# A change to a kernel

A Trainium2 kernel in raw Bass. Each change is traced through the code before it is run; then its result is given, and at the end why.

## The inputs

The reference program's inputs, by name, type and shape:

~~~text
x: float32 [2, 48, 48, 768]
L0_conv_qkv_w: float32 [768, 2304]
L0_conv_qkv_b: float32 [2304]
L0_conv_proj_w: float32 [768, 768]
L0_conv_proj_b: float32 [768]
L0_conv_rel_pos_h: float32 [95, 64]
L0_conv_rel_pos_w: float32 [95, 64]
L1_conv_w1: float32 [2, 8, 96, 96]
L1_conv_b1: float32 [2, 8, 96]
L1_conv_w2: float32 [2, 8, 96, 96]
L1_conv_b2: float32 [2, 8, 96]
~~~

## The kernel

This version passes the check below. Parts that the changes do not touch are left out, as marked.

~~~python
from contextlib import ExitStack
import concourse.bass as bass
import numpy as np
from concourse import mybir
from concourse.alu_op_type import AluOpType as ALU
F32 = mybir.dt.float32
F32R = mybir.dt.float32r
ACT = mybir.ActivationFunctionType
AX_X = mybir.AxisListType.X
P = 128
B, H, W, C = 2, 48, 48, 768
S = H * W
CT = C // P
HEADS, D = 12, 64
PAIRS = HEADS // 2
NP = B * PAIRS
KT = S // P
KG = 3
GK = S // KG
KW = W // KG
KR = P // KW
GROUPS = 32
# ... lines 23 to 26 left out
QC = 5
ROWS = [10, 10, 10, 10, 8]
QN = [r * W for r in ROWS]
Q0 = [10 * W * c for c in range(QC)]
QMAX = QN[0]
TG = 384
# ... lines 33 to 35 left out
NB, BS = 8, 96
KWF = W // 2 + 1
RI = 2
def natural(ap):
    return ap.rearrange("p (j h w) -> p h j w", j=KG, w=KW)
def project(nc, x, qkv_w, qk_bias, qkv_b, ident_d, ind_d, indT_d, qF, qHL, kHL, vD):
    with ExitStack() as ctx:
        def sb(name, shape, dt=F32):
            return ctx.enter_context(nc.sbuf_tensor("project_" + name, shape, dt))
        def sem(name):
            return ctx.enter_context(nc.semaphore("project_" + name))
# ... lines 47 to 49 left out
        ident = sb("ident", [P, P])
# ... lines 51 to 61 left out
        gs = sb("group_std", [GROUPS, 1])
# ... lines 63 to 74 left out
        ps = [ctx.enter_context(nc.psum_tensor(f"project_ps{i}", [P, 512], F32)) for i in range(8)]
        consts = sem("consts")
# ... lines 77 to 111 left out
        with nc.Block() as block:
# ... lines 113 to 253 left out
            def _(dve):
                nc.vector.memset(epst[:], EPS).then_inc(eps_set, 1)
                dve.wait_ge(consts, 5 * 16)
                with dve.Fori(0, B) as b:
# ... lines 258 to 306 left out
                    for o in range(OT):
# ... lines 308 to 310 left out
                        for c in range(QC):
# ... lines 312 to 315 left out
                            src = row[:, n % 2, 0:QN[c]]
# ... lines 317 to 321 left out
                    for vh in range(NVH):
# ... lines 323 to 328 left out
                        for t in range(KT):
                            n = vh * KT + t
                            dve.wait_ge(v_product, b * (NVH * KT) + n + 1)
                            dve.wait_ge(v_stored[n % 2], (b * (NVH * KT // 2) + n // 2) * 16)
# ... lines 333 to 335 left out
NU = H
NRP = NU // RQ
def relpos(nc, rev_h, rev_w, qF, relH, relW):
    with ExitStack() as ctx:
        def sb(name, shape, dt=F32):
            return ctx.enter_context(nc.sbuf_tensor("relpos_" + name, shape, dt))
        def sem(name):
            return ctx.enter_context(nc.semaphore("relpos_" + name))
# ... lines 344 to 348 left out
        ps = [ctx.enter_context(nc.psum_tensor(f"relpos_ps{i}", [2 * H, 512], F32)) for i in range(8)]
# ... lines 350 to 361 left out
        with nc.Block() as block:
            @block.gpsimd
            def _(pool):
                nc.gpsimd.memset(tab[:], 0.0).then_inc(tab_zero, 1)
                nc.gpsimd.memset(diff[:], 0.0).then_inc(diff_zero, 1)
            @block.sync
            def _(sp):
# ... lines 369 to 389 left out
            def _(pe):
                pe.wait_ge(diff_set, H)
                with pe.Fori(0, B) as b:
                    pe.wait_ge(q_loaded, (b + 1) * 16)
                    for u in range(UB):
                        kind, r = u // NU, u % NU
# ... lines 396 to 399 left out
                        if kind == 0:
                            cols = q[:].rearrange("p o (h w) -> p o h w", w=W)[:, :, :, r]
                            win = tab[:, 1].rearrange("p r s -> p (r s)")[:, 2 * (W - 1 - r):2 * (W - 1 - r) + 2 * W]
                        else:
                            cols = q[:, :, r * W:(r + 1) * W]
                            win = diff[:, r].rearrange("p k s -> p (k s)")
                        nc.tensor.matmul(ps[u % 8][:, 0:N], win, cols, start=True, stop=True).then_inc(product, 1)
            def part_of(u, part):
                kind, r = u // NU, u % NU
                if kind == 0:
                    return w_hl[:, part].rearrange("p o (h w) -> p o h w", w=W)[:, :, :, r]
                return h_hl[:, r // RQ % 2, part, :, r % RQ * W:(r % RQ + 1) * W]
            @block.scalar
            def _(act):
                with act.Fori(0, B) as b:
                    for u in range(UB):
                        act.wait_ge(product, b * UB + u + 1)
                        if u == 0:
                            act.wait_ge(w_stored, b * 2 * 16)
                        if u >= NU and u % RQ == 0:
                            g = (u - NU) // RQ
                            act.wait_ge(h_stored[g % 2], b * (NRP * 16) + g // 2 * 32)
                        nc.scalar.activation(part_of(u, 0), ps[u % 8][:, 0:N].rearrange("p (o n) -> p o n", n=W),
                                             ACT.Copy).then_inc(hi_set, 1)
            @block.vector
            def _(dve):
                dve.wait_ge(tab_loaded, 4 * 16)
                dve.wait_ge(diff_zero, 1)
                for r in range(H):
                    for s in range(2):
                        rows = slice(s * D, (s + 1) * D)
                        ins = nc.vector.tensor_scalar(diff[rows, r, :, s], tab[rows, 0, H - 1 - r:2 * H - 1 - r, s],
                                                      tab[rows, 0, 2 * H - 2 - r, s:s + 1], None, ALU.subtract)
                    ins.then_inc(diff_set, 1)
                with dve.Fori(0, B) as b:
                    for u in range(UB):
# ... lines 436 to 541 stand in the diff
        v = sb("v", [P, KT, P])
# ... lines 543 to 578 stand in the diff
                                 (d[D:D + W, 1, cols], rw[0]),
# ... lines 580 to 587 stand in the diff
                rows = slice(s * D, (s + 1) * D)
                d = ks[s].bitcast(F32)
# ... lines 590 to 702 stand in the diff
                                                        prob[:, m % NPB, :, 0:QN[c]], ALU.add).then_inc(added, 2)
                            else:
# ... lines 705 to 713 stand in the diff
FR = KWF * RI
CH = C // 2
TPC = NTT // KG
def out_project(nc, x, proj_w, proj_b, row_dft_d, aHL, x1D, rowsD):
    with ExitStack() as ctx:
        def sb(name, shape, dt=F32):
            return ctx.enter_context(nc.sbuf_tensor("out_" + name, shape, dt))
        def sem(name):
            return ctx.enter_context(nc.semaphore("out_" + name))
        a = sb("attention", [P, KG, 2, CT, GK], F32R)
        wraw = sb("w_raw", [P, 2, CT, CH])
        wp = sb("w_split", [P, 2, CT, C], F32R)
# ... lines 726 to 731 left out
        psA = [ctx.enter_context(nc.psum_tensor(f"out_a{i}", [TT, 2, 512], F32)) for i in range(2)]
        psF = [ctx.enter_context(nc.psum_tensor(f"out_f{i}", [TR * FR, 2, 512], F32)) for i in range(2)]
        consts = sem("consts")
# ... lines 735 to 737 left out
        a_loaded = [sem(f"a_loaded{j}") for j in range(KG)]
# ... lines 739 to 750 left out
        with nc.Block() as block:
            @block.sync
            def _(sp):
# ... lines 754 to 756 left out
                sp.dma_start(pb[:], proj_b.rearrange("(a c) -> a c", a=1).broadcast_to([TT, C])).then_inc(consts, 16)
                sp.dma_start(dft[:], row_dft_d).then_inc(consts, 16)
# ... lines 759 to 772 left out
            def _(pool):
                pool.wait_ge(consts, 32)
                with pool.Fori(0, B) as b:
                    for t in range(NTT):
                        pool.wait_ge(x_loaded[t % 4], b * (NTT // 4 * 16) + (t // 4 + 1) * 16)
                        pool.wait_ge(x1_set, b * NTT + max(t - 1, 0))
                        nc.gpsimd.tensor_tensor(xb[:, t % 2], xin[:, t % 4], pb[:], ALU.add).then_inc(biased, 1)
            @block.tensor
            def _(pe):
                pe.wait_ge(consts, 32)
                pe.wait_ge(w_set, 2)
                with pe.Fori(0, B) as b:
                    def transform(t):
                        pe.wait_ge(x1_set, b * NTT + t + 1)
                        pe.wait_ge(f_set, b * NTT + max(t - 1, 0))
                        for i in range(2):
                            mm = nc.tensor.matmul(psF[t % 2][:, i, 0:CH], dft[:], x1[:, t % 2, i * CH:(i + 1) * CH],
                                                  start=True, stop=True)
                        mm.then_inc(transformed, 1)
                    for t in range(NTT):
# ... lines 793 to 796 left out
                        for i in range(2):
                            k = 0
                            for ap, wq in ((0, 0), (0, 1), (1, 0)):
                                for ct in range(CT):
                                    mm = nc.tensor.matmul(psA[t % 2][:, i, 0:CH], a[:, j, ap, ct, u * TT:(u + 1) * TT],
# ... lines 802 to 804 left out
                        mm.then_inc(projected, 1)
# ... lines 806 to 809 left out
            def _(dve):
                dve.wait_ge(w_loaded, 32)
                for i in range(2):
                    cols = slice(i * CH, (i + 1) * CH)
                    nc.vector.tensor_copy(wp[:, 0, :, cols], wraw[:, i]).then_inc(w_hi, 1)
                    dve.wait_ge(w_hi, i + 1)
                    nc.vector.tensor_tensor(wp[:, 1, :, cols], wraw[:, i], wp[:, 0, :, cols].bitcast(F32),
                                            ALU.subtract).then_inc(w_set, 1)
# ... lines 818 to 828 left out
            def _(act):
# ... lines 830 to 842 left out
NG = (KWF + 1) // 2
# ... lines 844 to 847 left out
BH = NB // 2
def spectrum(nc, w1_d, b1_d, w2_d, b2_d, col_dft_d, icol_dft_d, indb_d, indbT_d, rowsD, specD):
    with ExitStack() as ctx:
        def sb(name, shape, dt=F32):
            return ctx.enter_context(nc.sbuf_tensor("spec_" + name, shape, dt))
        def sem(name):
            return ctx.enter_context(nc.semaphore("spec_" + name))
# ... lines 855 to 881 left out
        ps = [ctx.enter_context(nc.psum_tensor(f"spec_ps{i}", [P, 512], F32)) for i in range(8)]
        consts = sem("consts")
# ... lines 884 to 944 left out
            def _(pool):
                with pool.Fori(0, B) as b:
                    for u in range(U3):
                        half, i = u // NG, u % NG
                        m = kws(i)
                        pool.wait_ge(g_re, b * U3 + u + 1)
                        pool.wait_ge(g_im, b * U3 + u + 1)
                        for k in range(m):
                            pool.dma_start(spec_view[b, 2 * i + k][:, :, half * CH:(half + 1) * CH],
                                           g[k * H:(k + 1) * H, u % 2]).then_inc(g_stored[u % 2], 16)
                for i in range(2):
                    pool.wait_ge(g_stored[i], B * 2 * KWF // 2 * 16)
# ... lines 957 to 1152 left out
def image(nc, irow_dft_d, x1D, specD, out):
    with ExitStack() as ctx:
        def sb(name, shape, dt=F32):
            return ctx.enter_context(nc.sbuf_tensor("image_" + name, shape, dt))
        def sem(name):
            return ctx.enter_context(nc.semaphore("image_" + name))
        NBUF = 4
# ... lines 1160 to 1163 left out
        ps = [ctx.enter_context(nc.psum_tensor(f"image_ps{i}", [TT, 2, 512], F32)) for i in range(4)]
        consts = sem("consts")
        loaded = [sem(f"loaded{i}") for i in range(NBUF)]
        transformed = sem("transformed")
        o_set = sem("o_set")
        stored = [sem(f"stored{i}") for i in range(NBUF)]
# ... lines 1170 to 1173 left out
        with nc.Block() as block:
            @block.sync
            def _(sp):
                sp.dma_start(dft[:], irow_dft_d).then_inc(consts, 16)
                with sp.Fori(0, NS) as g:
                    for i in range(NBUF):
                        sp.wait_ge(o_set, g * NBUF)
                        sp.dma_start(f[:, i], f_view[g * NBUF + i]).then_inc(loaded[i], 16)
                        sp.dma_start(x1[:, i], x_view[g * NBUF + i]).then_inc(loaded[i], 16)
            @block.tensor
            def _(pe):
                pe.wait_ge(consts, 16)
                with pe.Fori(0, NS) as g:
                    for i in range(NBUF):
                        pe.wait_ge(loaded[i], g * 32 + 32)
                        pe.wait_ge(o_set, g * NBUF)
                        for h in range(2):
                            mm = nc.tensor.matmul(ps[i][:, h, 0:CH], dft[:], f[:, i, h * CH:(h + 1) * CH],
                                                  start=True, stop=True)
                        mm.then_inc(transformed, 1)
            @block.vector
            def _(dve):
                with dve.Fori(0, NS) as g:
                    for i in range(NBUF):
                        dve.wait_ge(transformed, g * NBUF + i + 1)
                        dve.wait_ge(stored[i], g * 16)
                        nc.vector.tensor_tensor(o[:, i].rearrange("p (h c) -> p h c", h=2), ps[i][:, :, 0:CH],
                                                x1[:, i].rearrange("p (h c) -> p h c", h=2), ALU.add).then_inc(o_set, 1)
            @block.scalar
            def _(act):
                with act.Fori(0, NS) as g:
                    for i in range(NBUF):
                        act.wait_ge(o_set, g * NBUF + i + 1)
                        act.dma_start(o_view[g * NBUF + i], o[:, i]).then_inc(stored[i], 16)
                for i in range(NBUF):
                    act.wait_ge(stored[i], NS * 16)
def tables():
# ... lines 1211 to 1222 left out
    keys = np.arange(S).reshape(H, KG, KW).transpose(1, 0, 2).reshape(-1)
    kh, kw = keys // W, keys % W
    rows = (np.arange(H)[:, None] == kh).astype(f32)
    cols = (np.arange(W)[:, None] == kw).astype(f32)
    part = (np.arange(KW)[:, None] == kw % KW).astype(f32)
    t["hot_max"] = np.concatenate([rows, part])
    t["hot2"] = np.concatenate([cols, rows[:16]])
    t["hot3"] = np.concatenate([cols, rows[16:], rows[:-1], np.ones((1, S), f32)])
    c, s = cs(W, KWF, W)
    row = np.zeros((TR, W, TR, KWF, RI))
    irow = np.zeros((TR, KWF, RI, TR, W))
# ... lines 1234 to 1237 left out
    t["row_dft"] = (row.reshape(TT, TR * FR) / W ** 0.5).astype(f32)
    t["irow_dft"] = (irow.reshape(TR * FR, TT) / W ** 0.5).astype(f32)
# ... lines 1240 to 1243 left out
    icol = np.zeros((2, H, 3, 2, H))
    for k in range(2):
        icol[k, :, 0, k], icol[k, :, 1, k], icol[k, :, 2, k] = c, s, -s
    t["icol_dft"] = (icol.reshape(2 * H, 3, 2 * H) / H ** 0.5).astype(f32)
    return t
def build(nc, a, out):
    def scratch(name, shape):
        return nc.dram_tensor(name, shape, F32).ap()
    x = a["x"].rearrange("b h w c -> b (h w) c")
    qF = scratch("q_scratch", (NP, P, S))
    qHL = scratch("q_split_scratch", (NP, P, 2, S))
    kHL = scratch("k_split_scratch", (NP, P, 2, S))
# ... lines 1256 to 1269 stand in the diff
def kernel(**inputs):
    import concourse.bacc as bacc
    from concourse.bass_utils import run_bass_kernel_spmd
    i = {k: np.asarray(v) for k, v in inputs.items()}
    arrays = dict(
        x=i["x"], qkv_w=i["L0_conv_qkv_w"], qkv_b=i["L0_conv_qkv_b"],
        qk_bias=i["L0_conv_qkv_b"][:2 * C].reshape(2 * PAIRS, P).T,
        proj_w=i["L0_conv_proj_w"], proj_b=i["L0_conv_proj_b"],
        rev_h=i["L0_conv_rel_pos_h"][::-1].T, rev_w=i["L0_conv_rel_pos_w"][::-1].T,
        w1=i["L1_conv_w1"], b1=i["L1_conv_b1"].transpose(2, 1, 0),
        w2=i["L1_conv_w2"], b2=i["L1_conv_b2"].transpose(1, 0, 2).reshape(-1), **tables())
    arrays = {k: np.ascontiguousarray(v) for k, v in arrays.items()}
    nc = bacc.Bacc("TRN2", target_bir_lowering=False, num_devices=1)
    aps = {k: nc.dram_tensor(f"in_{k}", v.shape, F32, kind="ExternalInput").ap() for k, v in arrays.items()}
    out = nc.dram_tensor("out_image", (B, H, W, C), F32, kind="ExternalOutput").ap()
# ... lines 1285 to 1287 left out
~~~

## The check

Each version is built for the chip and then run in the instruction-level simulator with its race detector on. The run must end, and the outputs must be finite and agree with the reference within bounds. A version can fail by a data race, a semaphore race, a deadlock, NaN or inf, wrong values, a read of memory that it has not written, or a refusal by the build. The simulator fills memory that was never written with NaN and refuses most reads of bytes that still belong to an earlier tile.

## Change 1, to the kernel above

~~~diff
--- before.py
+++ after.py
@@ -436,106 +436,42 @@
                         dve.wait_ge(hi_set, b * UB + u + 1)
                         nc.vector.tensor_tensor(part_of(u, 1), ps[u % 8][:, 0:N].rearrange("p (o n) -> p o n", n=W),
                                                 part_of(u, 0).bitcast(F32), ALU.subtract).then_inc(lo_set, 1)
-def rowmax(nc, ident_d, onehot_max, qHL, kHL, relH, relW):
-    with ExitStack() as ctx:
-        def sb(name, shape, dt=F32):
-            return ctx.enter_context(nc.sbuf_tensor("rowmax_" + name, shape, dt))
-        def sem(name):
-            return ctx.enter_context(nc.semaphore("rowmax_" + name))
-        ident = sb("ident", [P, P])
-        hot = sb("hot", [P, S])
-        qs = [sb(f"q{s}", [P, KG, S], F32R) for s in range(2)]
-        ks = [sb(f"k{s}", [P, S], F32R) for s in range(2)]
-        part_max = sb("part_max", [P, 2, KT, KG])
-        mx = sb("max", [P, 2, KT])
-        neg = sb("negated", [KT, 2, P], F32R)
-        ps = [ctx.enter_context(nc.psum_tensor(f"rowmax_ps{i}", [P, 2, 512], F32)) for i in range(3)]
-        pt = ctx.enter_context(nc.psum_tensor("rowmax_pt", [KT, 512], F32))
-        consts = sem("consts")
-        hot_set = sem("hot_set")
-        loaded = [sem(f"loaded{s}") for s in range(2)]
-        scores = sem("scores")
-        reduced = sem("reduced")
-        max_set = sem("max_set")
-        turned = sem("turned")
-        neg_set = sem("neg_set")
-        stored = [sem(f"stored{s}") for s in range(2)]
-        UH = KT * KG
-        LOADS = 1 + 3 * KG
-        HN = GK // 2
-        with nc.Block() as block:
-            @block.sync
-            def _(sp):
-                sp.dma_start(ident[:], ident_d).then_inc(consts, 16)
-                sp.dma_start(hot[D:P], onehot_max).then_inc(consts, 16)
-                with sp.Fori(0, NP) as n:
-                    for s in range(2):
-                            sp.wait_ge(scores, n * (2 * UH))
-                            sp.dma_start(ks[s][0:D].bitcast(F32), kHL[n, s * D:(s + 1) * D, 0]).then_inc(loaded[s], 16)
-                            for j in range(KG):
-                                dst = qs[s].bitcast(F32)
-                                sp.dma_start(dst[0:D, j], qHL[n, s * D:(s + 1) * D, 0]).then_inc(loaded[s], 16)
-                                sp.dma_start(dst[D:D + H, j], relH[n, 0].rearrange("(k s) q -> k s q", s=2)[:, s]
-                                             ).then_inc(loaded[s], 16)
-                                sp.dma_start(dst[D + H:P, j], relW[n, 0].rearrange("(k s) q -> k s q", s=2)[
-                                    j * KW:(j + 1) * KW, s]).then_inc(loaded[s], 16)
-            @block.tensor
-            def _(pe):
-                pe.wait_ge(consts, 32)
-                pe.wait_ge(hot_set, 2)
-                with pe.Fori(0, NP) as n:
-                    for s in range(2):
-                        pe.wait_ge(loaded[s], (n + 1) * (LOADS * 16))
-                        for u in range(UH):
-                            t, j = u // KG, u % KG
-                            m = s * UH + u
-                            if m >= 3:
-                                pe.wait_ge(reduced, n * (2 * UH) + m - 2)
-                            else:
-                                pe.wait_ge(reduced, n * (2 * UH))
-                            for i in range(2):
-                                mm = nc.tensor.matmul(ps[m % 3][:, i, 0:HN], qs[s][:, j, t * P:(t + 1) * P],
-                                                      ks[s][:, j * GK + i * HN:j * GK + (i + 1) * HN],
-                                                      start=True, stop=True)
-                            mm.then_inc(scores, 1)
-                        pe.wait_ge(max_set, n * 2 + s + 1)
-                        pe.wait_ge(neg_set, n * 2 + s)
-                        nc.tensor.transpose(pt[:, 0:P], mx[:, s], ident[:]).then_inc(turned, 1)
-            @block.scalar
-            def _(act):
-                with act.Fori(0, NP) as n:
-                    for s in range(2):
-                            act.wait_ge(neg_set, n * 2 + s + 1)
-                            act.dma_start(relH[n, 1, 2 * (H - 1) + s].rearrange("(t p) -> t p", p=P),
-                                          neg[:, s].bitcast(F32)).then_inc(stored[s], 16)
-                for s in range(2):
-                    act.wait_ge(stored[s], NP * 16)
-            @block.vector
-            def _(dve):
-                dve.wait_ge(consts, 32)
-                for s in range(2):
-                    nc.vector.tensor_copy(ks[s][D:P], hot[D:P]).then_inc(hot_set, 1)
-                with dve.Fori(0, NP) as n:
-                    for s in range(2):
-                        for u in range(UH):
-                            m = s * UH + u
-                            dve.wait_ge(scores, n * (2 * UH) + m + 1)
-                            nc.vector.tensor_reduce(part_max[:, s, u // KG, u % KG:u % KG + 1], ps[m % 3][:, :, 0:HN],
-                                                    mybir.AxisListType.XY, ALU.max).then_inc(reduced, 1)
-                        dve.wait_ge(reduced, n * (2 * UH) + (s + 1) * UH)
-                        nc.vector.tensor_reduce(mx[:, s], part_max[:, s], AX_X, ALU.max).then_inc(max_set, 1)
-                        dve.wait_ge(turned, n * 2 + s + 1)
-                        dve.wait_ge(stored[s], n * 16)
-                        nc.vector.tensor_scalar(neg[:, s], pt[:, 0:P], -1.0, None, ALU.mult).then_inc(neg_set, 1)
 SLOTS = QC * KT
 NPB = 4
-def attend(nc, hot2_d, hot3_d, qHL, kHL, vD, relH, relW, aHL):
+NSB = 3
+UNITS = 2 * KT * KG
+UH = KT * KG
+PIECES = 4
+UP = UNITS // PIECES
+AHEAD = SLOTS - 9
+def units_of(m):
+    return range(-(-m * UNITS // AHEAD), min(-(-(m + 1) * UNITS // AHEAD), UNITS))
+def guests():
+    slots, done = [], 0
+    for m in range(SLOTS):
+        c, t = m // KT, m % KT
+        units = [("unit", u) for u in units_of(m)]
+        before, after = units[:1], units[1:]
+        if c >= 1 and t == 2:
+            after.append(("sum", c - 1))
+        for s in range(2):
+            if m >= 2 and (s + 1) * UH - 1 in units_of(m - 2):
+                after.append(("turn", s))
+        slots.append((before, after))
+    order = [g for before, after in slots for g in before + after] + [("sum", QC - 1)]
+    return slots, {g: i for i, g in enumerate(order)}
+GUESTS, GUEST_AT = guests()
+def guest_at(what, ahead):
+    return GUEST_AT[what] if ahead else what[1]
+NG = len(GUEST_AT)
+NG0 = UNITS + 2
+def attend(nc, ident_d, hot_max_d, hot2_d, hot3_d, qHL, kHL, vD, relH, relW, maxD, aHL):
     with ExitStack() as ctx:
         def sb(name, shape, dt=F32):
             return ctx.enter_context(nc.sbuf_tensor("attend_" + name, shape, dt))
         def sem(name):
             return ctx.enter_context(nc.semaphore("attend_" + name))
-        hot = sb("hot", [P, 2, S])
+        stage = sb("stage", [P, 2, S])
         qs = [sb(f"q{s}", [P, 3, S], F32R) for s in range(2)]
         ks = [sb(f"k{s}", [P, 2, S], F32R) for s in range(2)]
         k3 = sb("k_hot", [P, S], F32R)
@@ -543,36 +479,54 @@
         pe_ones = sb("ones", [P, D])
         prob = sb("prob", [P, NPB, 2, QMAX])
         acc = sb("prob_sum", [P, 2, 2, QMAX])
-        inv = sb("inverse", [P, QMAX])
+        o_raw = sb("o_raw", [P, QMAX])
         o32 = sb("o", [P, QMAX])
         ohl = sb("o_split", [P, 2, 2, QMAX], F32R)
-        psS = [ctx.enter_context(nc.psum_tensor(f"attend_s{i}", [P, 2, 512], F32)) for i in range(2)]
-        psO = [ctx.enter_context(nc.psum_tensor(f"attend_o{i}", [P, 512], F32)) for i in range(2)]
-        psL = ctx.enter_context(nc.psum_tensor("attend_l", [P, 512], F32))
+        qa = [sb(f"qa{i}", [P, KG, S // 2], F32R) for i in range(2)]
+        ka = sb("ka", [P, 2, S], F32R)
+        ident = sb("ident", [P, P])
+        part_max = sb("part_max", [P, 2, KT, KG])
+        mx = sb("max", [P, 2, KT])
+        neg = sb("negated", [KT, 2, P], F32R)
+        psS = [ctx.enter_context(nc.psum_tensor(f"attend_s{i}", [P, 512], F32)) for i in range(NSB)]
+        psO = ctx.enter_context(nc.psum_tensor("attend_sum", [P, 512], F32))
+        psG = [ctx.enter_context(nc.psum_tensor(f"attend_guest{i}", [P, 2, 512], F32)) for i in range(2)]
         hot_loaded = sem("hot_loaded")
         hot_set = sem("hot_set")
         ones_set = sem("ones_set")
         q_loaded = [sem(f"q_loaded{c}") for c in range(QC)]
         kv_loaded = [sem(f"kv_loaded{j}") for j in range(KG)]
+        max_loaded = [sem(f"max_loaded{i}") for i in range(2)]
+        qa_loaded = [sem(f"qa_loaded{i}") for i in range(2)]
+        ka_loaded = [sem(f"ka_loaded{s}") for s in range(2)]
         scores = sem("scores")
         exped = sem("exped")
         weighed = sem("weighed")
         added = sem("added")
+        unit_done = sem("unit_done")
         summed = sem("summed")
-        inv_set = sem("inv_set")
-        o_set = sem("o_set")
+        turned = sem("turned")
+        guest_read = sem("guest_read")
+        max_set = sem("max_set")
+        max_stored = [sem(f"max_stored{s}") for s in range(2)]
+        o_copied = sem("o_copied")
+        normalised = sem("normalised")
         ohi_set = sem("ohi_set")
         olo_set = sem("olo_set")
         stored = [sem(f"stored{i}") for i in range(2)]
-        QL, KL = 16, 7
+        QL, KL, QAL = 18, 7, 3 * KG
         TJ = KT // KG
+        HN = GK // 2
+        LAST = NP - 1
+        def head_rows(rel, n, a, s):
+            return rel[n, a].rearrange("(k s) q -> k s q", s=2)[:, s]
         def load_q(sp, n, c):
             cols = slice(Q0[c], Q0[c] + QN[c])
             for s in range(2):
                 rows = slice(s * D, (s + 1) * D)
                 d = qs[s].bitcast(F32)
-                rh = [relH[n, a].rearrange("(k s) q -> k s q", s=2)[:, s, cols] for a in range(2)]
-                rw = [relW[n, a].rearrange("(k s) q -> k s q", s=2)[:, s, cols] for a in range(2)]
+                rh = [head_rows(relH, n, a, s)[:, cols] for a in range(2)]
+                rw = [head_rows(relW, n, a, s)[:, cols] for a in range(2)]
                 for dst, src in ((d[0:D, 0, cols], qHL[n, rows, 0, cols]),
                                  (d[D:P, 0, cols], qHL[n, rows, 0, cols]),
                                  (d[0:D, 1, cols], qHL[n, rows, 1, cols]),
@@ -580,8 +534,13 @@
                                  (d[D + W:P, 1, cols], rh[0][0:16]),
                                  (d[0:W, 2, cols], rw[1]),
                                  (d[W:W + H - 16, 2, cols], rh[0][16:H]),
-                                 (d[W + H - 16:P, 2, cols], rh[1])):
+                                 (d[W + H - 16:P - 16, 2, cols], rh[1][0:32]),
+                                 (d[P - 16:P - 1, 2, cols], rh[1][32:H - 1])):
                     sp.dma_start(dst, src).then_inc(q_loaded[c], 16)
+        def load_max(sp, n, i):
+            cols = slice(0, Q0[QC - 1]) if i == 0 else slice(Q0[QC - 1], S)
+            for s in range(2):
+                sp.dma_start(qs[s].bitcast(F32)[P - 1:P, 2, cols], maxD[n, s:s + 1, cols]).then_inc(max_loaded[i], 16)
         def load_kv(sp, n, j):
             cols = slice(j * GK, (j + 1) * GK)
             for s in range(2):
@@ -590,113 +549,242 @@
                 for dst, part in ((d[0:D, 0, cols], 0), (d[D:P, 0, cols], 1), (d[0:D, 1, cols], 0)):
                     sp.dma_start(dst, kHL[n, rows, part, cols]).then_inc(kv_loaded[j], 16)
             sp.dma_start(v[:, j * TJ:(j + 1) * TJ], vD[n][:, j * TJ:(j + 1) * TJ]).then_inc(kv_loaded[j], 16)
+        def load_qa(eng, n, p):
+            s, cols = p // 2, slice(p % 2 * (S // 2), (p % 2 + 1) * (S // 2))
+            d = qa[p % 2].bitcast(F32)
+            for j in range(KG):
+                for dst, src in ((d[0:D, j], qHL[n, s * D:(s + 1) * D, 0, cols]),
+                                 (d[D:D + H, j], head_rows(relH, n, 0, s)[:, cols]),
+                                 (d[D + H:P, j], head_rows(relW, n, 0, s)[j * KW:(j + 1) * KW, cols])):
+                    eng.dma_start(dst, src).then_inc(qa_loaded[p % 2], 16)
+        def load_ka(eng, n, s):
+            eng.dma_start(ka.bitcast(F32)[0:D, s], kHL[n, s * D:(s + 1) * D, 0]).then_inc(ka_loaded[s], 16)
+        def store_max(eng, n, s):
+            eng.dma_start(maxD[n, s].rearrange("(t p) -> t p", p=P), neg[:, s].bitcast(F32)).then_inc(max_stored[s], 16)
         with nc.Block() as block:
             @block.sync
             def _(sp):
-                sp.dma_start(hot[D:P, 0], hot2_d).then_inc(hot_loaded, 16)
-                sp.dma_start(hot[:, 1], hot3_d).then_inc(hot_loaded, 16)
-                load_kv(sp, 0, 0)
+                sp.dma_start(prob[D:P].rearrange("p a b q -> p (a b q)")[:, 0:S], hot_max_d).then_inc(hot_loaded, 16)
+                sp.dma_start(ident[:], ident_d).then_inc(hot_loaded, 16)
+                sp.dma_start(stage[D:P, 0], hot2_d).then_inc(hot_loaded, 16)
+                sp.dma_start(stage[:, 1], hot3_d).then_inc(hot_loaded, 16)
+                for j in range(KG):
+                    load_kv(sp, 0, j)
                 load_q(sp, 0, 0)
-                for j in range(1, KG):
-                    load_kv(sp, 0, j)
                 for c in range(1, QC):
                     load_q(sp, 0, c)
-                with sp.Fori(0, NP - 1) as n:
+                for s in range(2):
+                    sp.wait_ge(max_stored[s], 16)
+                for i in range(2):
+                    load_max(sp, 0, i)
+                with sp.Fori(0, LAST) as n:
                     for c in range(QC - 1):
-                        sp.wait_ge(scores, n * SLOTS + (c + 1) * KT)
+                        sp.wait_ge(scores, n * (2 * SLOTS) + (c + 1) * (2 * KT))
                         load_q(sp, n + 1, c)
                     for j in range(KG):
                         sp.wait_ge(weighed, n * SLOTS + (QC - 1) * KT + (j + 1) * TJ)
                         load_kv(sp, n + 1, j)
-                    sp.wait_ge(scores, (n + 1) * SLOTS)
+                        if j == 1:
+                            for s in range(2):
+                                sp.wait_ge(max_stored[s], (n + 2) * 16)
+                            load_max(sp, n + 1, 0)
+                    sp.wait_ge(scores, (n + 1) * (2 * SLOTS))
                     load_q(sp, n + 1, QC - 1)
+                    load_max(sp, n + 1, 1)
             @block.gpsimd
             def _(pool):
                 nc.gpsimd.memset(pe_ones[:], 1.0).then_inc(ones_set, 1)
-                with pool.Fori(0, NP) as n:
-                    for c in range(QC):
-                        pool.wait_ge(olo_set, n * QC + c + 1)
-                        pool.dma_start(aHL[n][:, :, Q0[c]:Q0[c] + QN[c]],
-                                       ohl[:, c % 2, :, 0:QN[c]].bitcast(F32)).then_inc(stored[c % 2], 16)
+                for s in range(2):
+                    load_ka(pool, 0, s)
+                    load_qa(pool, 0, s)
+                for s in range(2):
+                    pool.wait_ge(unit_done, (s + 1) * UP)
+                    load_qa(pool, 0, 2 + s)
+                    pool.wait_ge(guest_read, (s + 1) * (UH + 1))
+                    store_max(pool, 0, s)
+                def store_out(n, c):
+                    pool.wait_ge(olo_set, n * QC + c + 1)
+                    pool.dma_start(aHL[n][:, :, Q0[c]:Q0[c] + QN[c]],
+                                   ohl[:, c % 2, :, 0:QN[c]].bitcast(F32)).then_inc(stored[c % 2], 16)
+                with pool.Fori(0, LAST) as n:
+                    for p in range(2):
+                        pool.wait_ge(unit_done, n * UNITS + (PIECES - 1 + p) * UP)
+                        load_qa(pool, n + 1, p)
+                    for s in range(2):
+                        load_ka(pool, n + 1, s)
+                    store_out(n, 0)
+                    pool.wait_ge(unit_done, (n + 1) * UNITS + UP)
+                    load_qa(pool, n + 1, 2)
+                    store_out(n, 1)
+                    pool.wait_ge(unit_done, (n + 1) * UNITS + 2 * UP)
+                    load_qa(pool, n + 1, 3)
+                    pool.wait_ge(guest_read, NG0 + n * NG + GUEST_AT["turn", 0] + 1)
+                    store_max(pool, n + 1, 0)
+                    store_out(n, 2)
+                    store_out(n, 3)
+                    pool.wait_ge(guest_read, NG0 + n * NG + GUEST_AT["turn", 1] + 1)
+                    store_max(pool, n + 1, 1)
+                    store_out(n, 4)
+                for c in range(QC):
+                    store_out(LAST, c)
                 pool.wait_ge(stored[0], NP * 3 * 16)
                 pool.wait_ge(stored[1], NP * 2 * 16)
+                for s in range(2):
+                    pool.wait_ge(max_stored[s], NP * 16)
             @block.tensor
             def _(pe):
-                pe.wait_ge(hot_set, 3)
-                pe.wait_ge(ones_set, 1)
-                with pe.Fori(0, NP) as n:
-                    def weigh(m):
-                        c, t = m // KT, m % KT
-                        pe.wait_ge(exped, n * SLOTS + m + 1)
-                        if t == 0:
-                            pe.wait_ge(o_set, n * QC + max(c - 1, 0))
-                        for s in range(2):
-                            mm = nc.tensor.matmul(psO[c % 2][s * D:(s + 1) * D, 0:QN[c]], v[:, t, s * D:(s + 1) * D],
-                                                  prob[:, m % NPB, s, 0:QN[c]], start=t == 0, stop=t == KT - 1)
-                        mm.then_inc(weighed, 1)
-                    def sum_probs(c):
-                        pe.wait_ge(added, n * SLOTS + (c + 1) * KT)
-                        pe.wait_ge(inv_set, n * QC + c)
-                        for s in range(2):
-                            mm = nc.tensor.matmul(psL[s * D:(s + 1) * D, 0:QN[c]], pe_ones[:],
-                                                  acc[:, c % 2, s, 0:QN[c]], start=True, stop=True)
-                        mm.then_inc(summed, 1)
+                def unit(n, u, g):
+                    s, t, j = u // UH, u % UH // KG, u % KG
+                    p = u // UP
+                    if u % UP == 0:
+                        pe.wait_ge(qa_loaded[p % 2], n * (2 * QAL * 16) + (p // 2 + 1) * (QAL * 16))
+                    if u % UH == 0:
+                        pe.wait_ge(ka_loaded[s], (n + 1) * 16)
+                    tq = t % (KT // 2)
+                    for i in range(2):
+                        mm = nc.tensor.matmul(psG[g][:, i, 0:HN], qa[p % 2][:, j, tq * P:(tq + 1) * P],
+                                              ka[:, s, j * GK + i * HN:j * GK + (i + 1) * HN], start=True, stop=True)
+                    mm.then_inc(unit_done, 1)
+                def turn(n, s, g):
+                    pe.wait_ge(max_set, n * 2 + s + 1)
+                    nc.tensor.transpose(psG[g][0:KT, 0, 0:P], mx[:, s], ident[:]).then_inc(turned, 1)
+                def sum_probs(n, c, g):
+                    pe.wait_ge(added, n * SLOTS + (c + 1) * KT)
+                    for s in range(2):
+                        mm = nc.tensor.matmul(psG[g][s * D:(s + 1) * D, 0, 0:QN[c]], pe_ones[:],
+                                              acc[:, c % 2, s, 0:QN[c]], start=True, stop=True)
+                    mm.then_inc(summed, 1)
+                def guest(n, what, ahead):
+                    kind, i = what
+                    at = guest_at(what, ahead)
+                    pe.wait_ge(guest_read, NG0 + n * NG + max(at - 1, 0))
+                    if kind == "unit":
+                        unit(n + 1, i, at % 2)
+                    elif kind == "turn":
+                        turn(n + 1, i, at % 2)
+                    else:
+                        sum_probs(n, i, at % 2)
+                def weigh(n, m):
+                    c, t = m // KT, m % KT
+                    pe.wait_ge(exped, n * (2 * SLOTS) + 2 * m + 2)
+                    if t == 0:
+                        pe.wait_ge(o_copied, n * QC + c)
+                    for s in range(2):
+                        mm = nc.tensor.matmul(psO[s * D:(s + 1) * D, 0:QN[c]], v[:, t, s * D:(s + 1) * D],
+                                              prob[:, m % NPB, s, 0:QN[c]], start=t == 0, stop=t == KT - 1)
+                    mm.then_inc(weighed, 1)
+                def pair(n, ahead):
                     for m in range(SLOTS):
                         c, t = m // KT, m % KT
+                        before, after = ([g for g in gs if ahead or g[0] == "sum"] for gs in GUESTS[m])
+                        for g in before:
+                            guest(n, g, ahead)
                         if t == 0:
                             pe.wait_ge(q_loaded[c], (n + 1) * (QL * 16))
+                            if c in (0, QC - 1):
+                                pe.wait_ge(max_loaded[c // (QC - 1)], (n + 1) * 32)
                         if c == 0 and t % TJ == 0:
                             pe.wait_ge(kv_loaded[t // TJ], (n + 1) * (KL * 16))
-                        pe.wait_ge(exped, n * SLOTS + max(m - 1, 0))
                         cols = slice(Q0[c], Q0[c] + QN[c])
                         keys = slice(t * P, (t + 1) * P)
                         for s in range(2):
-                            out = psS[m % 2][:, s, 0:QN[c]]
+                            k = 2 * m + s
+                            pe.wait_ge(exped, n * (2 * SLOTS) + max(k - NSB + 1, 0))
+                            out = psS[k % NSB][:, 0:QN[c]]
                             nc.tensor.matmul(out, ks[s][:, 0, keys], qs[s][:, 0, cols], start=True, stop=False)
                             nc.tensor.matmul(out, ks[s][:, 1, keys], qs[s][:, 1, cols], start=False, stop=False)
-                            mm = nc.tensor.matmul(out, k3[:, keys], qs[s][:, 2, cols], start=False, stop=True)
-                        mm.then_inc(scores, 1)
+                            nc.tensor.matmul(out, k3[:, keys], qs[s][:, 2, cols], start=False, stop=True
+                                             ).then_inc(scores, 1)
+                        for g in after:
+                            guest(n, g, ahead)
                         if m >= 1:
-                            weigh(m - 1)
-                        if c >= 1 and t == 2:
-                            sum_probs(c - 1)
-                    weigh(SLOTS - 1)
-                    sum_probs(QC - 1)
+                            weigh(n, m - 1)
+                    weigh(n, SLOTS - 1)
+                    guest(n, ("sum", QC - 1), ahead)
+                pe.wait_ge(hot_set, 5)
+                pe.wait_ge(ones_set, 1)
+                for s in range(2):
+                    for u in range(s * UH, (s + 1) * UH):
+                        if u + s >= 2:
+                            pe.wait_ge(guest_read, u + s - 1)
+                        unit(0, u, (u + s) % 2)
+                    pe.wait_ge(guest_read, (s + 1) * (UH + 1) - 2)
+                    turn(0, s, ((s + 1) * (UH + 1) - 1) % 2)
+                with pe.Fori(0, LAST) as n:
+                    pair(n, True)
+                pair(LAST, False)
             @block.scalar
             def _(act):
+                def copy_out(n, c):
+                    act.wait_ge(weighed, n * SLOTS + (c + 1) * KT)
+                    act.wait_ge(olo_set, n * QC + c)
+                    nc.scalar.activation(o_raw[:, 0:QN[c]], psO[:, 0:QN[c]], ACT.Copy).then_inc(o_copied, 1)
+                def round_out(n, c):
+                    act.wait_ge(normalised, n * QC + c + 1)
+                    act.wait_ge(stored[c % 2], n * ((3 - c % 2) * 16) + c // 2 * 16)
+                    nc.scalar.activation(ohl[:, c % 2, 0, 0:QN[c]], o32[:, 0:QN[c]], ACT.Copy).then_inc(ohi_set, 1)
                 with act.Fori(0, NP) as n:
                     for m in range(SLOTS):
-                        c = m // KT
-                        act.wait_ge(scores, n * SLOTS + m + 1)
-                        act.wait_ge(weighed, n * SLOTS + max(m - NPB + 1, 0))
-                        act.wait_ge(added, n * SLOTS + max(m - NPB + 1, 0))
-                        nc.scalar.activation(prob[:, m % NPB, :, 0:QN[c]], psS[m % 2][:, :, 0:QN[c]],
-                                             ACT.Exp).then_inc(exped, 1)
+                        c, t = m // KT, m % KT
+                        for s in range(2):
+                            act.wait_ge(scores, n * (2 * SLOTS) + 2 * m + s + 1)
+                            if s == 0:
+                                if m == 0:
+                                    act.wait_ge(hot_set, 5)
+                                act.wait_ge(weighed, n * SLOTS + max(m - NPB + 1, 0))
+                                act.wait_ge(added, n * SLOTS + max(m - NPB + 1, 0))
+                            nc.scalar.activation(prob[:, m % NPB, s, 0:QN[c]], psS[(2 * m + s) % NSB][:, 0:QN[c]],
+                                                 ACT.Exp).then_inc(exped, 1)
+                        if c >= 1 and t == 0:
+                            copy_out(n, c - 1)
+                        if c >= 1 and t == 4:
+                            round_out(n, c - 1)
+                    copy_out(n, QC - 1)
+                    round_out(n, QC - 1)
             @block.vector
             def _(dve):
-                dve.wait_ge(hot_loaded, 32)
-                for s in range(2):
-                    nc.vector.tensor_copy(ks[s][D:P, 1], hot[D:P, 0]).then_inc(hot_set, 1)
-                nc.vector.tensor_copy(k3[:], hot[:, 1]).then_inc(hot_set, 1)
-                with dve.Fori(0, NP) as n:
-                    def normalise(c):
-                        w = slice(0, QN[c])
-                        dve.wait_ge(summed, n * QC + c + 1)
-                        nc.vector.reciprocal(inv[:, w], psL[:, w]).then_inc(inv_set, 1)
-                        dve.wait_ge(inv_set, n * QC + c + 1)
-                        dve.wait_ge(weighed, n * SLOTS + (c + 1) * KT)
-                        nc.vector.tensor_tensor(o32[:, w], psO[c % 2][:, w], inv[:, w], ALU.mult).then_inc(o_set, 1)
-                        dve.wait_ge(o_set, n * QC + c + 1)
-                        dve.wait_ge(stored[c % 2], n * ((3 - c % 2) * 16) + c // 2 * 16)
-                        nc.vector.tensor_copy(ohl[:, c % 2, 0, w], o32[:, w]).then_inc(ohi_set, 1)
-                        dve.wait_ge(ohi_set, n * QC + c + 1)
-                        nc.vector.tensor_tensor(ohl[:, c % 2, 1, w], o32[:, w], ohl[:, c % 2, 0, w].bitcast(F32),
-                                                ALU.subtract).then_inc(olo_set, 1)
+                def reduce_unit(n, u, g):
+                    s, t, j = u // UH, u % UH // KG, u % KG
+                    dve.wait_ge(unit_done, n * UNITS + u + 1)
+                    nc.vector.tensor_reduce(part_max[:, s, t, j:j + 1], psG[g][:, :, 0:HN],
+                                            mybir.AxisListType.XY, ALU.max).then_inc(guest_read, 1)
+                def reduce_head(n, s, units_read):
+                    dve.wait_ge(guest_read, units_read)
+                    nc.vector.tensor_reduce(mx[:, s], part_max[:, s], AX_X, ALU.max).then_inc(max_set, 1)
+                def negate(n, s, g):
+                    dve.wait_ge(turned, n * 2 + s + 1)
+                    dve.wait_ge(max_stored[s], n * 16)
+                    nc.vector.tensor_scalar(neg[:, s], psG[g][0:KT, 0, 0:P], -1.0, None, ALU.mult).then_inc(guest_read, 1)
+                def normalise(n, c, g, read):
+                    w = slice(0, QN[c])
+                    dve.wait_ge(summed, n * QC + c + 1)
+                    nc.vector.reciprocal(o32[:, w], psG[g][:, 0, w]).then_inc(guest_read, 1)
+                    dve.wait_ge(o_copied, n * QC + c + 1)
+                    dve.wait_ge(guest_read, read)
+                    nc.vector.tensor_tensor(o32[:, w], o_raw[:, w], o32[:, w], ALU.mult).then_inc(normalised, 1)
+                def split_out(n, c):
+                    w = slice(0, QN[c])
+                    dve.wait_ge(ohi_set, n * QC + c + 1)
+                    nc.vector.tensor_tensor(ohl[:, c % 2, 1, w], o32[:, w], ohl[:, c % 2, 0, w].bitcast(F32),
+                                            ALU.subtract).then_inc(olo_set, 1)
+                def guest(n, what, ahead):
+                    kind, i = what
+                    g = guest_at(what, ahead) % 2
+                    if kind == "unit":
+                        reduce_unit(n + 1, i, g)
+                    elif kind == "turn":
+                        negate(n + 1, i, g)
+                    else:
+                        normalise(n, i, g, NG0 + n * NG + guest_at(what, ahead) + 1)
+                def pair(n, ahead):
                     for m in range(SLOTS):
                         c, t = m // KT, m % KT
+                        before, after = ([g for g in gs if ahead or g[0] == "sum"] for gs in GUESTS[m])
+                        for g in before:
+                            guest(n, g, ahead)
                         if t > 0:
                             total = acc[:, c % 2, :, 0:QN[c]]
-                            dve.wait_ge(exped, n * SLOTS + m + 1)
+                            dve.wait_ge(exped, n * (2 * SLOTS) + 2 * m + 2)
                             if t == 1:
                                 dve.wait_ge(summed, n * QC + max(c - 1, 0))
                                 nc.vector.tensor_tensor(total, prob[:, (m - 1) % NPB, :, 0:QN[c]],
@@ -705,9 +793,30 @@
                                 dve.wait_ge(added, n * SLOTS + m)
                                 nc.vector.tensor_tensor(total, total, prob[:, m % NPB, :, 0:QN[c]],
                                                         ALU.add).then_inc(added, 1)
-                        if c >= 1 and t == 3:
-                            normalise(c - 1)
-                    normalise(QC - 1)
+                        if c >= 1 and t == 5:
+                            split_out(n, c - 1)
+                        for g in after:
+                            guest(n, g, ahead)
+                        for s in range(2):
+                            if ahead and (s + 1) * UH - 1 in units_of(m):
+                                reduce_head(n + 1, s, NG0 + n * NG + GUEST_AT["unit", (s + 1) * UH - 1] + 1)
+                    guest(n, ("sum", QC - 1), ahead)
+                    split_out(n, QC - 1)
+                dve.wait_ge(hot_loaded, 4 * 16)
+                for s in range(2):
+                    nc.vector.tensor_copy(ka[D:P, s], prob[D:P].rearrange("p a b q -> p (a b q)")[:, 0:S]
+                                          ).then_inc(hot_set, 1)
+                for s in range(2):
+                    nc.vector.tensor_copy(ks[s][D:P, 1], stage[D:P, 0]).then_inc(hot_set, 1)
+                nc.vector.tensor_copy(k3[:], stage[:, 1]).then_inc(hot_set, 1)
+                for s in range(2):
+                    for u in range(s * UH, (s + 1) * UH):
+                        reduce_unit(0, u, (u + s) % 2)
+                    reduce_head(0, s, (s + 1) * (UH + 1) - 1)
+                    negate(0, s, ((s + 1) * (UH + 1) - 1) % 2)
+                with dve.Fori(0, LAST) as n:
+                    pair(n, True)
+                pair(LAST, False)
 TR = 2
 TT = TR * W
 NTT = H // TR
@@ -1256,14 +1365,14 @@
     vD = scratch("v_scratch", (NP, P, KT, P))
     relH = scratch("row_logits_scratch", (NP, 2, 2 * H, S))
     relW = scratch("column_logits_scratch", (NP, 2, 2 * W, S))
+    maxD = scratch("maximum_scratch", (NP, 2, S))
     aHL = scratch("attention_scratch", (NP, P, 2, S))
     x1D = scratch("x1_scratch", (B, S, C))
     rowsD = scratch("row_spectrum_scratch", (B, H, KWF, RI, C))
     specD = scratch("mixed_spectrum_scratch", (B, H, KWF, RI, C))
     project(nc, x, a["qkv_w"], a["qk_bias"], a["qkv_b"], a["ident"], a["ind"], a["indT"], qF, qHL, kHL, vD)
     relpos(nc, a["rev_h"], a["rev_w"], qF, relH, relW)
-    rowmax(nc, a["ident"], a["hot_max"], qHL, kHL, relH, relW)
-    attend(nc, a["hot2"], a["hot3"], qHL, kHL, vD, relH, relW, aHL)
+    attend(nc, a["ident"], a["hot_max"], a["hot2"], a["hot3"], qHL, kHL, vD, relH, relW, maxD, aHL)
     out_project(nc, x, a["proj_w"], a["proj_b"], a["row_dft"], aHL, x1D, rowsD)
     spectrum(nc, a["w1"], a["b1"], a["w2"], a["b2"], a["col_dft"], a["icol_dft"], a["indb"], a["indbT"], rowsD, specD)
     image(nc, a["irow_dft"], x1D, specD, out.rearrange("b h w c -> b (h w) c"))
~~~

### Trace

1. The diff, hunk by hunk.
 - Hunk 1 removes `rowmax`. It adds the module names `NSB`, `UNITS`, `UH`, `PIECES`, `UP`, `AHEAD`, `GUESTS`, `GUEST_AT`, `NG`, `NG0`, gives `attend` new arguments, and renames `hot` to `stage`.
 - Hunk 2 alters the SBUF list (`o_raw`, `qa`, `ka`, `ident`, `part_max`, `mx`, `neg`), PSUM (`psS` three, `psO` one, `psG` two) and the semaphores. It sets `QL` to 18.
 - Hunk 3 splits the last `rh[1]` load and adds `load_max` on row P-1.
 - Hunk 4 adds `load_qa`, `load_ka` and `store_max`, and rewrites all five engine streams around guests in `psG`.
 - Hunk 5 puts the guests, the prologue and the peeled last pair on the vector engine.
 - Hunk 6 adds `maxD` and drops the `rowmax` call.

2. Space.
 - SBUF bytes per partition: stage 18432, qs 55296, ks 36864, k3 9216, v 9216, ones 256, prob 15360, acc 7680, o_raw and o32 3840, ohl 7680, qa 27648, ka 18432, ident 512, part_max 432, mx 144, neg 1024. The sum is 212032.
 - The Trainium skill's SBUF page gives about 208 KiB usable; taken as about 212,800, about 800 bytes remain.
 - PSUM takes 3 + 1 + 2·2 = 8 banks of the 8.

3. Are the constants borrowed through `prob` safe? `hot_max` is staged in `prob[D:P]`, 2304 of 3840 floats, and copied into `ka[D:P]` after `hot_loaded` reaches 64. The first exponential could overwrite it, but `act.wait_ge(hot_set, 5)` at m == 0 follows all five copies. `k3` and `ks` row blocks come from `stage`, whose bytes nobody overwrites.

4. Load counts.
 - `load_q` issues 9 copies per head, 18 per chunk, equal to `QL`. Widths in the third block: W, 32, 32, 15, then row 127 from `load_max`, which makes 128.
 - `load_qa` issues 9 copies, equal to `QAL`. Per pair each `qa_loaded` gets two such loads, matching `n * (2 * QAL * 16)`.
 - `load_max` gives 32 per index, matching `(n + 1) * 32`.

5. Guest numbers. `UNITS` is 2·18·3 = 108, `SLOTS` 90, `AHEAD` 81. `units_of(0)` is {0, 1}, `units_of(1)` {2}, `units_of(2)` {3}. The order list holds 108 units, 2 turns and 5 sums, so `len(GUEST_AT)` is 115. The prologue makes 110 reads, equal to `NG0`. Within one pair guest `at` uses `psG[at % 2]`, and PE waits for `guest_read` at `NG0 + n * NG + max(at - 1, 0)`, meaning that guest at-2 has been read.

6. First pair, n = 0. Guest 0 waits for 110, so the whole prologue is read. Guest 2 waits for 111, so the reduction of guest 0 in the same tile is done. With the term in `NG` multiplied by 0, these lines hold.

7. Could n = 0 deadlock?
 - `load_qa(1, 0)` needs `unit_done` 81 and `load_qa(1, 1)` needs 108; the prologue gives 108.
 - `load_qa(1, 2)` follows `store_out(0, 0)`, whose split stands at slot 23, while unit 54 stands near slot 40.
 - `load_qa(1, 3)` follows `store_out(0, 1)` at slot 41, ahead of unit 81 near slot 60.
 - The two stores of maxima need turns at slots 41 and 82, both before the end of the pair. No cycle appears here.

8. What value does `NG` have when `attend` runs? Hunk 1 sets `NG = len(GUEST_AT)` at module level. Further down, outside the diff and also at module level, stands `NG = (KWF + 1) // 2`, placed before `spectrum`. `KWF` is 48 // 2 + 1 = 25, so that line gives 13. `attend` takes no `NG` argument and assigns none locally, so it looks the global up when `build` calls it, after the whole module has been read. It sees 13. `NG0` was computed on its own line as 110 and keeps its value.

9. Second pair, n = 1. After pair 0 the true count is 110 + 115 = 225. Guest 0 of pair 1 waits for 110 + 13 = 123, which is already met. Does anything else order it after the reciprocal of sum 4 in `psG[0]`? Unit 0 also waits on `qa_loaded[0]` for pair 2, whose load the pool issues only after `store_out(0, 4)`, which waits for `olo_set` 5. That split comes after the reciprocal, so this particular write is ordered by another road.

10. Guest 2 of pair 1 is unit 2, in slot 1's `before`.
 - PE writes `psG[0]` with two matmuls. The reader of the earlier content is `reduce_unit` for unit 0, also on `psG[0]`, whose completion raises `guest_read` to 226.
 - The wait is 110 + 13 + 1 = 124, already met.
 - The other PE waits between unit 0 and unit 2 are `q_loaded`, `max_loaded`, `kv_loaded`, and `exped` for the scores of slot 0. Those `exped` targets are at most n·180, results of pair 0. `unit` waits on loads only when `u % UP == 0`, so unit 2 adds none. No `weigh` is issued in slot 0.
 - Nothing therefore orders the vector read of unit 0 before PE's overwrite of the same two banks.

11. Does same-engine order help? PE and the vector engine are different engines. The Trainium skill's PSUM page says a TensorE write and a VectorE access to one bank and quadrant at once raise a collision, with no arbitration by the hardware. The only gate was `guest_read`.

12. Remaining uses of the small `NG`.
 - `reduce_head` at n = 1 waits for far less than the count after the last unit, so `mx` can be reduced from `part_max` columns whose writes are not waited for. The Trainium skill's vector page warns that such a same-engine read after write is unsafe without a semaphore.
 - `store_max(pool, n + 1, 0)` waits for 110 + 13 + `GUEST_AT["turn", 0]` + 1, below the 225 already reached, so it can read `neg` before `negate`.
 - `normalise` has the same shortfall between its reciprocal and the multiply.
 - All these waits are too low, never too high, so they remove order and cannot cause a hang.

13. Weighing. The space fits, pair 0 is ordered, and loads are counted correctly. The fault is the later `NG` of 13 replacing 115. From n = 1 the guest waits stop holding, and the first unprotected overwrite is unit 2 into `psG[0]` against the vector reduction of unit 0. Wrong values could follow, but the unordered access stands on every schedule and should be reported first by the race detector. The forecast is a data race in PSUM during the second pair.

Verdict before the run: it fails with a data race (chance of passing: 3 in 100).

### Result

The version failed with a data race.

~~~text
PsumBankConflict: PSUM bank conflict (core 0): DVE READ(attend_guest0) and the earlier PE WRITE(attend_guest0) both use PSUM bank 4, partitions 0-31, and nothing orders them: the earlier instruction is PE instruction #5305 and engine DVE is only synchronized with PE instructions through #5296.
Prior Instruction I-7698 :  PE Matmult wait:S[attend_guest_read]>=R[PE_tmp_7695] out=[dt.float32@attend_guest0_set:[[1024, 128], [1, 384]]] in=[dt.float32r@attend_ka_set+1536:[[4608, 128], [1, 384]], dt.float32r@attend_qa0_set+2304:[[3456, 128], [1, 128]]] start_tensor_calc=True stop_tensor_calc=True tile_size=(128, 128) tile_position=(0, 0) 
Current Instruction I-12064 : DVE TensorReduce wait:S[attend_unit_done]>=R[DVE_tmp_12061] out=[dt.float32@attend_part_max_set:[[108, 128], [1, 1]]] in=[dt.float32@attend_guest0_set:[[1024, 128], [512, 2], [1, 384]]] op=AluOpType.max axis=AxisListType.XY  update:S[attend_guest_read]++1
~~~

## Trying a fix

Steps 8 to 10 already found this: with `NG` 13, not 115, PE #5305, the first matmul of unit 2, may write `attend_guest0` (`ka` offset 1536, `qa0` offset 2304) before DVE reduces unit 0 from it; DVE is synchronised with PE only through #5296. The repair binds the guest count inside `attend`, untouched by `spectrum`.

~~~diff
--- before.py
+++ after.py
@@ -464,5 +464,4 @@
 def guest_at(what, ahead):
     return GUEST_AT[what] if ahead else what[1]
-NG = len(GUEST_AT)
 NG0 = UNITS + 2
 def attend(nc, ident_d, hot_max_d, hot2_d, hot3_d, qHL, kHL, vD, relH, relW, maxD, aHL):
@@ -519,4 +518,5 @@
         HN = GK // 2
         LAST = NP - 1
+        NG = len(GUEST_AT)
         def head_rows(rel, n, a, s):
             return rel[n, a].rearrange("(k s) q -> k s q", s=2)[:, s]
~~~

All guest waits in `attend` now read the local 115, so pair 1 starts from 225 reads and guest 2 waits for 226, after unit 0 is reduced. The same binding mends `reduce_head`, `normalise` and both `store_max` waits, while `spectrum` keeps 13. No memory is added. The higher targets could expose a cycle or a second fault in later pairs, but each counted read precedes its wait in the printed streams, so a pass is likely. Chance of passing: 90 in 100.

The patched version passed the check.

The pass confirms that the binding of `NG` inside `attend` cures the fault: every wait written with `NG` there now counts 115 per pair, and the guests in attention are kept. The patched version was not run on a chip. The order added is the one that the change intended, and nothing is given up. The run did not test the waits of `reduce_head`, `normalise` and `store_max` one by one; all take the same binding.

## Why change 1 failed

The deciding rule is Python name lookup, seen in the code: a function that assigns no local name, and stands inside no function that assigns it, reads the global at call time, so the last module-level assignment counts. Before the change, `rowmax` had PSUM tensors of its own, and `pe.wait_ge(reduced, n * (2 * UH) + m - 2)` guarded them with a local `UH`.

A chip is exposed to the same fault (not run): the two engines can collide on the bank, and unit 0's scores can be overwritten before their maximum is taken.

The trace in hindsight. Step 8 decided it, finding 13 in place of 115, and step 10 named the very pair of the message. Recounted, 225, 226, 124, the 212032 bytes and the eight banks hold. The first result settles that no other wait orders the pair, as step 10 argued. Step 12's low waits in `reduce_head`, `store_max` and `normalise` were not reported by that run; at n = 1 `reduce_head` for head 0 waits for 179 where 281 is needed. The patched version does not have them, because each takes the `NG` bound inside `attend`. That `NG0` stays 110 rests on no left-out line assigning it again; the pass is in keeping with that.

To carry over. When a change adds module-level constants that functions read at call time, search the whole file for any other assignment of the same name, since the last one counts for the readers of both, and compute semaphore targets with the last value for the second loop trip, since n = 0 hides a wrong multiplier.
